# First full version of the two-layer GNN kernel in raw Bass: node tables, edge loop with merged scatter-adds, and a dense pair-count attention pass

A Trainium2 kernel in raw Bass, reviewed for correctness before it was run.

## The reference

~~~python
import numpy as np
import jax
import jax.numpy as jnp
def _softmax(x, axis=-1):
    return jax.nn.softmax(x, axis=axis)
def _gelu(x):
    return jax.nn.gelu(x, approximate=True)
def _silu(x):
    return jax.nn.silu(x)
def _sigmoid(x):
    return jax.nn.sigmoid(x)
def _layernorm(x, axis=-1, eps=1e-05):
    m = jnp.mean(x, axis=axis, keepdims=True)
    v = jnp.var(x, axis=axis, keepdims=True)
    return (x - m) / jnp.sqrt(v + eps)
def _scatter_add(tgt, idx, src, axis=0):
    return tgt.at[idx].add(src)
def _segment_sum(src, seg, n):
    return jax.ops.segment_sum(src, seg, n)
kernel_name = 'mk_gnn_preln_d2_gnn_r32_e9fbed'
def setup_inputs(seed: int=0):
    np.random.seed(seed)
    _w = jnp.asarray
    def _rec_inputs():
        import jax
        import jax.numpy as jnp
        _gk = jax.random.key(seed)
        x = -0.0005121 + 1.001 * jax.random.normal(jax.random.fold_in(_gk, 1), (3125, 64), jnp.float32)
        src = jax.random.randint(jax.random.fold_in(_gk, 2), (100000,), 0, 3125, jnp.int32)
        dst = jnp.minimum((3125 * jax.random.uniform(jax.random.fold_in(_gk, 3), (100000,)) ** 2.0).astype(jnp.int32), 99999)
        _o = jnp.argsort(dst, stable=True)
        src = src[_o]
        dst = dst[_o]
        edge_weight = jax.random.uniform(jax.random.fold_in(_gk, 12), (100000,), jnp.float32, 0.0, 0.999998)
        return (x, src, dst, edge_weight)
    x, src, dst, edge_weight = _rec_inputs()
    def _L0_gnn_setup():
        import jax, jax.numpy as jnp
        import numpy as np
        N_NODES = 50000
        N_EDGES = 25000
        D_FEAT = 64
        HIDDEN = 128
        def _ebm(edge_input, t, W1, b1, Wt, bt, W2, b2):
            t_emb = jax.nn.silu(t[:, None] * Wt + bt)
            h = jax.nn.silu(edge_input @ W1 + t_emb + b1)
            return h @ W2 + b2
        key = jax.random.key(seed)
        ks = jax.random.split(key, 8)
        x = jax.random.normal(ks[0], (N_NODES, D_FEAT), dtype=jnp.float32)
        edge_index = jax.random.randint(ks[1], (2, N_EDGES), 0, N_NODES, dtype=jnp.int64)
        t = jax.random.uniform(ks[2], (N_EDGES,), dtype=jnp.float32)
        s1 = 1.0 / np.sqrt(2 * D_FEAT)
        s2 = 1.0 / np.sqrt(HIDDEN)
        W1 = jax.random.normal(ks[3], (2 * D_FEAT, HIDDEN), dtype=jnp.float32) * s1
        b1 = jnp.zeros((HIDDEN,), dtype=jnp.float32)
        Wt = jax.random.normal(ks[4], (1, HIDDEN), dtype=jnp.float32)
        bt = jnp.zeros((HIDDEN,), dtype=jnp.float32)
        W2 = jax.random.normal(ks[5], (HIDDEN, 2 * D_FEAT), dtype=jnp.float32) * s2
        b2 = jnp.zeros((2 * D_FEAT,), dtype=jnp.float32)
        return {'x': x, 'edge_index': edge_index, 't': t, 'W1': W1, 'b1': b1, 'Wt': Wt, 'bt': bt, 'W2': W2, 'b2': b2}
    _L0_gnn_all = _L0_gnn_setup()
    _L0_gnn_in = {k: v for k, v in _L0_gnn_all.items() if k in ('W1', 'b1', 'Wt', 'bt', 'W2', 'b2')}
    del _L0_gnn_all
    def _L1_gnn_setup():
        import jax, jax.numpy as jnp
        import numpy as np
        N_NODES = 50000
        N_EDGES = 25000
        IN_DIM = 64
        OUT_DIM = 64
        ALPHA = 0.2
        key = jax.random.key(seed)
        k1, k2, k3, k4 = jax.random.split(key, 4)
        x = jax.random.normal(k1, (N_NODES, IN_DIM), dtype=jnp.float32)
        edge_index = jax.random.randint(k2, (2, N_EDGES), 0, N_NODES, dtype=jnp.int64)
        W = jax.random.normal(k3, (OUT_DIM, IN_DIM), dtype=jnp.float32) * (1.0 / np.sqrt(IN_DIM))
        a = jax.random.normal(k4, (1, 2 * OUT_DIM), dtype=jnp.float32) * (1.0 / np.sqrt(2 * OUT_DIM))
        return {'x': x, 'edge_index': edge_index, 'W': W, 'a': a}
    _L1_gnn_all = _L1_gnn_setup()
    _L1_gnn_in = {k: v for k, v in _L1_gnn_all.items() if k in ('W', 'a')}
    del _L1_gnn_all
    return {'x': x, 'src': src, 'dst': dst, 'edge_weight': edge_weight, 'L0_gnn_W1': _L0_gnn_in['W1'], 'L0_gnn_b1': _L0_gnn_in['b1'], 'L0_gnn_Wt': _L0_gnn_in['Wt'], 'L0_gnn_bt': _L0_gnn_in['bt'], 'L0_gnn_W2': _L0_gnn_in['W2'], 'L0_gnn_b2': _L0_gnn_in['b2'], 'L1_gnn_W': _L1_gnn_in['W'], 'L1_gnn_a': _L1_gnn_in['a']}
def reference(x, src, dst, edge_weight, L0_gnn_W1, L0_gnn_b1, L0_gnn_Wt, L0_gnn_bt, L0_gnn_W2, L0_gnn_b2, L1_gnn_W, L1_gnn_a):
    import jax
    import jax.numpy as jnp
    def _L0_gnn_ref(x, edge_index, t, W1, b1, Wt, bt, W2, b2):
        import jax, jax.numpy as jnp
        import numpy as np
        N_NODES = 50000
        N_EDGES = 25000
        D_FEAT = 64
        HIDDEN = 128
        def _ebm(edge_input, t, W1, b1, Wt, bt, W2, b2):
            t_emb = jax.nn.silu(t[:, None] * Wt + bt)
            h = jax.nn.silu(edge_input @ W1 + t_emb + b1)
            return h @ W2 + b2
        row, col = (edge_index[0], edge_index[1])
        edge_input = jnp.concatenate([x[row], x[col]], axis=1)
        edge_output = _ebm(edge_input, t, W1, b1, Wt, bt, W2, b2)
        d = edge_output.shape[1] // 2
        src_update = edge_output[:, :d]
        tgt_update = edge_output[:, d:]
        update = jnp.concatenate([src_update, tgt_update], axis=0)
        idx = jnp.concatenate([row, col], axis=0)
        return jax.ops.segment_sum(update, idx, num_segments=x.shape[0])
    def _L1_gnn_ref(x, edge_index, W, a):
        import jax, jax.numpy as jnp
        import numpy as np
        N_NODES = 50000
        N_EDGES = 25000
        IN_DIM = 64
        OUT_DIM = 64
        ALPHA = 0.2
        num_nodes = x.shape[0]
        h = x @ W.T
        src, dst = (edge_index[0], edge_index[1])
        a_src = a[0, :OUT_DIM]
        a_dst = a[0, OUT_DIM:]
        e = jax.nn.leaky_relu(h[src] @ a_src + h[dst] @ a_dst, ALPHA)
        seg_max = jax.ops.segment_max(e, src, num_segments=num_nodes)
        exp_e = jnp.exp(e - seg_max[src])
        denom = jax.ops.segment_sum(exp_e, src, num_segments=num_nodes)
        attention = exp_e / denom[src]
        h_prime = jax.ops.segment_sum(attention[:, None] * h[src], dst, num_segments=num_nodes)
        return jax.nn.elu(h_prime)
    edge_index = jnp.stack([src, dst])
    h = jnp.maximum(_layernorm(x, axis=-1), 0.0)
    x = x + _L0_gnn_ref(h, edge_index, edge_weight, L0_gnn_W1, L0_gnn_b1, L0_gnn_Wt, L0_gnn_bt, L0_gnn_W2, L0_gnn_b2)
    h = jnp.maximum(_layernorm(x, axis=-1), 0.0)
    x = x + _L1_gnn_ref(h, edge_index, L1_gnn_W, L1_gnn_a)
    return x
_drawn_inputs = setup_inputs
def setup_inputs(seed=0):
    import zlib
    import numpy as np
    out = dict(_drawn_inputs(seed))
    spreads = {'L0_gnn_b1': (0.0, 0.1), 'L0_gnn_bt': (0.0, 0.1), 'L0_gnn_b2': (0.0, 0.1)}
    factors = {'L1_gnn_a': 8.0}
    for name, (base, spread) in spreads.items():
        noise = np.random.default_rng([zlib.crc32(name.encode()), seed]).standard_normal(out[name].shape)
        drawn = base * np.exp(spread * noise) if base else spread * noise
        out[name] = jnp.asarray(drawn.astype(out[name].dtype))
    for name, factor in factors.items():
        out[name] = (out[name] * factor).astype(out[name].dtype)
    return out
~~~

## The kernel

A first version; none has passed the check yet.

The kernel computes both pre-norm graph layers on one core. It builds per-node halves of the first MLP layer, gathers them per edge, and merges duplicate keys inside each 125-edge column with an equality-matrix matmul. Unique rows are then added into DRAM accumulators while a table of (src, dst) multiplicities is counted. The attention layer runs densely over that table: a masked row max, exp, weighting by multiplicity, and a PSUM accumulation over 25 source tiles, followed by ELU and the residual. Ordering inside each block is by hand-placed semaphores, with the edge loop software-pipelined over two buffers.

~~~python
from contextlib import ExitStack
import numpy as np
import concourse.bass as bass
from concourse import mybir
P = 128
F32 = mybir.dt.float32
I32 = mybir.dt.int32
ALU = mybir.AluOpType
ACT = mybir.ActivationFunctionType
AX_X = mybir.AxisListType.X
EPS = 1e-5
SLOPE = 0.2
FAR = 1e30
BANK = 512
def build(nc, x, src, dst, edge_weight, W1, b1, Wt, bt, W2, b2, W, a, identity, below, spare, out):
    N, D = x.shape
    E = src.shape[0]
    H = W1.shape[1]
    NT = (N + P - 1) // P
    REST = N - (NT - 1) * P
    EP = max(k for k in range(1, P + 1) if E % k == 0)
    ET = E // EP
    U = 4
    G = ET // U
    R = G // 2
    W_ROW = H + 1
    assert ET == U * G and G == 2 * R and U * H == BANK and U * EP <= BANK and R >= 3 and 2 * D == H
    acc_src = nc.dram_tensor("acc_src", (N + EP, W_ROW), F32, kind="Internal").ap()
    acc_dst = nc.dram_tensor("acc_dst", (N + EP, W_ROW), F32, kind="Internal").ap()
    pairs = nc.dram_tensor("pairs", (N * N + EP, 1), F32, kind="Internal").ap()
    table_p = nc.dram_tensor("table_p", (N, H), F32, kind="Internal").ap()
    table_q = nc.dram_tensor("table_q", (N, H), F32, kind="Internal").ap()
    def rows(t):
        return P if t < NT - 1 else REST
    with ExitStack() as ctx:
        def sb(name, shape, dt=F32):
            return ctx.enter_context(nc.sbuf_tensor(name, shape, dt))
        def sem(name):
            return ctx.enter_context(nc.semaphore(name))
        ident = sb("ident", [P, P])
        x_sb = sb("x_sb", [P, NT, D])
        w2_sb = sb("w2_sb", [H, 2 * D])
        b2_row = sb("b2_row", [P, 2 * D])
        w_sb = sb("w_sb", [D, D])
        a_row = sb("a_row", [P, 2 * D])
        stats = sb("stats", [P, NT, 6])
        mean_var = sb("mean_var", [P, NT, 2])
        std = sb("std", [P, NT, 1])
        rstd = sb("rstd", [P, NT, 1])
        h_sb = sb("h_sb", [P, NT, D])
        psum = [ctx.enter_context(nc.psum_tensor(f"ps{i}", [P, BANK], F32)) for i in range(8)]
        loaded = sem("loaded")
        dve_step = sem("dve_step")
        zeros_set = sem("zeros_set")
        tail_set = sem("tail_set")
        zeroed = sem("zeroed")
        std_ready = sem("std_ready")
        var_ready = sem("var_ready")
        h_ready = sem("h_ready")
        hT_ready = sem("hT_ready")
        hT_used = sem("hT_used")
        pq_ready = sem("pq_ready")
        pq_copied = sem("pq_copied")
        stored = [sem("stored_0"), sem("stored_1")]
        class Chain:
            def __init__(self):
                self.n = 0
            def __call__(self, eng, ins):
                self.n += 1
                ins.then_inc(dve_step, 1)
                eng.wait_ge(dve_step, self.n)
        chain = Chain()
        def layer_norm(dve, step, rows_in, which):
            for t in range(NT):
                last = dve.bn_stats(stats[:, t, :], rows_in[:, t, :])
            step(dve, last)
            for t in range(NT):
                last = dve.bn_aggr(mean_var[:, t, :], stats[:, t, :])
            step(dve, last)
            dve.tensor_scalar(mean_var[:, :, 1:2], mean_var[:, :, 1:2], EPS, None,
                              ALU.add).then_inc(var_ready, 1)
            dve.wait_ge(std_ready, 1 + which)
            step(dve, dve.reciprocal(rstd[:, :, :], std[:, :, :]))
            step(dve, dve.tensor_tensor(h_sb[:, :, :], rows_in[:, :, :],
                                        mean_var[:, :, 0:1].to_broadcast([P, NT, D]), ALU.subtract))
            step(dve, dve.tensor_tensor(h_sb[:, :, :], h_sb[:, :, :],
                                        rstd[:, :, :].to_broadcast([P, NT, D]), ALU.mult))
            dve.tensor_scalar(h_sb[:, :, :], h_sb[:, :, :], 0.0, None, ALU.max).then_inc(h_ready, 1)
        with ExitStack() as early:
            def esb(name, shape, dt=F32):
                return early.enter_context(nc.sbuf_tensor(name, shape, dt))
            zeros = esb("zeros", [P, N])
            w1a = esb("w1a", [D + 1, H])
            w1b = esb("w1b", [D, H])
            hT = esb("hT", [D + 1, NT, P])
            pq = esb("pq", [P, 2, 2, H])
            with nc.Block() as block:
                def copy_pq(dve, t):
                    dve.wait_ge(pq_ready, t + 1)
                    if t >= 2:
                        dve.wait_ge(stored[t % 2], 32 * (t // 2))
                    dve.tensor_copy(pq[:, t % 2, :, :].rearrange("p a h -> p (a h)"),
                                    psum[2 + t % 2][:, 0:2 * H]).then_inc(pq_copied, 1)
                @block.sync
                def _(sp):
                    full = (NT - 1) * P
                    sp.wait_ge(tail_set, 1)
                    loads = [
                        (x_sb[:, 0:NT - 1, :], x[0:full, :].rearrange("(t p) d -> p t d", p=P)),
                        (x_sb[0:REST, NT - 1, :], x[full:N, :]),
                        (ident[:, :], identity),
                        (w1a[0:D, :], W1[0:D, :]),
                        (w1a[D:D + 1, :], b1.rearrange("(o n) -> o n", o=1)),
                        (w1b[:, :], W1[D:2 * D, :]),
                        (w2_sb[:, :], W2),
                        (b2_row[:, :], b2.rearrange("(o n) -> o n", o=1).to_broadcast([P, 2 * D])),
                        (w_sb[:, :], W),
                        (a_row[:, :], a.to_broadcast([P, 2 * D])),
                    ]
                    for to, of in loads:
                        sp.dma_start(to, of).then_inc(loaded, 16)
                    assert len(loads) == 10
                    for t in range(NT):
                        n = rows(t)
                        sp.wait_ge(pq_copied, t + 1)
                        sp.dma_start(table_p[t * P:t * P + n, :], pq[0:n, t % 2, 0, :]).then_inc(stored[t % 2], 16)
                        sp.dma_start(table_q[t * P:t * P + n, :], pq[0:n, t % 2, 1, :]).then_inc(stored[t % 2], 16)
                    sp.wait_ge(stored[0], 32 * ((NT + 1) // 2))
                    sp.wait_ge(stored[1], 32 * (NT // 2))
                @block.gpsimd
                def _(pool):
                    pool.memset(zeros[:, :], 0.0).then_inc(zeros_set, 1)
                @block.scalar
                def _(act):
                    act.wait_ge(zeros_set, 1)
                    n = 0
                    for k in range(N // EP):
                        act.dma_start(pairs[k * EP * N:(k + 1) * EP * N, :].rearrange("(p c) o -> p (c o)", p=EP),
                                      zeros[0:EP, :]).then_inc(zeroed, 16)
                        n += 1
                    for acc in (acc_src, acc_dst):
                        for k in range((N + EP) // EP):
                            act.dma_start(acc[k * EP:(k + 1) * EP, :], zeros[0:EP, 0:W_ROW]).then_inc(zeroed, 16)
                            n += 1
                    act.dma_start(pairs[N * N:N * N + EP, :], zeros[0:EP, 0:1]).then_inc(zeroed, 16)
                    n += 1
                    act.wait_ge(var_ready, 1)
                    nc.scalar.activation(std[:, :, :], mean_var[:, :, 1:2], ACT.Sqrt).then_inc(std_ready, 1)
                    act.wait_ge(zeroed, 16 * n)
                @block.vector
                def _(dve):
                    dve.memset(x_sb[:, NT - 1, :], 0.0).then_inc(tail_set, 1)
                    dve.memset(hT[D:D + 1, :, :], 1.0)
                    dve.wait_ge(loaded, 160)
                    layer_norm(dve, chain, x_sb, 0)
                    for t in range(NT):
                        dve.wait_ge(hT_ready, t + 1)
                        dve.tensor_copy(hT[0:D, t, :], psum[t % 2][0:D, 0:P]).then_inc(hT_used, 1)
                        if t >= 1:
                            copy_pq(dve, t - 1)
                    copy_pq(dve, NT - 1)
                @block.tensor
                def _(pe):
                    pe.wait_ge(loaded, 160)
                    pe.wait_ge(h_ready, 1)
                    for t in range(NT + 1):
                        if t < NT:
                            if t >= 2:
                                pe.wait_ge(hT_used, t - 1)
                            pe.transpose(psum[t % 2][0:D, 0:P], h_sb[:, t, :], ident[:, :]).then_inc(hT_ready, 1)
                        if t >= 1:
                            u = t - 1
                            pe.wait_ge(hT_used, u + 1)
                            if u >= 2:
                                pe.wait_ge(pq_copied, u - 1)
                            pe.matmul(psum[2 + u % 2][:, 0:H], hT[:, u, :], w1a[:, :], start=True, stop=True)
                            pe.matmul(psum[2 + u % 2][:, H:2 * H], hT[0:D, u, :], w1b[:, :],
                                      start=True, stop=True).then_inc(pq_ready, 1)
        with ExitStack() as mid:
            def msb(name, shape, dt=F32):
                return mid.enter_context(nc.sbuf_tensor(name, shape, dt))
            src_all = msb("src_all", [EP, ET], I32)
            dst_all = msb("dst_all", [EP, ET], I32)
            t_all = msb("t_all", [EP, ET])
            wt_row = msb("wt_row", [EP, H])
            bt_row = msb("bt_row", [EP, H])
            lower = msb("lower", [EP, EP])
            spare_sb = msb("spare_sb", [EP, 3])
            key_i = msb("key_i", [EP, 2, 2, U], I32)
            key_f = msb("key_f", [EP, 2, 3, U])
            temb = msb("temb", [EP, 2, U, H])
            t_now = msb("t_now", [EP, 2, U])
            rows_p = msb("rows_p", [EP, 2, U, H])
            rows_q = msb("rows_q", [EP, 2, U, H])
            equal = msb("equal", [EP, 2, 6, U, EP])
            counts = msb("counts", [EP, 2, 6, U])
            move = msb("move", [EP, 2, 3, U])
            to_row = msb("to_row", [EP, 2, 3, U], I32)
            hid = msb("hid", [EP, 2, U, H])
            sums = msb("sums", [EP, 2, 2, U, W_ROW])
            counted = msb("counted", [EP, 2, U])
            edges_loaded = sem("edges_loaded")
            keys_ready = sem("keys_ready")
            temb_in = sem("temb_in")
            temb_out = sem("temb_out")
            keys_turned = sem("keys_turned")
            equal_ready = sem("equal_ready")
            rows_ready = sem("rows_ready")
            pre_ready = sem("pre_ready")
            hid_ready = sem("hid_ready")
            summed = sem("summed")
            sums_ready = sem("sums_ready")
            fetched = [sem("fetched_0"), sem("fetched_1")]
            added_src = sem("added_src")
            added_dst = sem("added_dst")
            added_pair = sem("added_pair")
            key_step = sem("key_step")
            pre_step = sem("pre_step")
            KEY_STEPS = 7
            def rounds(eng, work):
                work(0)
                with eng.Fori(1, R - 1) as r:
                    work(r)
                work(R - 1)
            def known(r, n):
                return isinstance(r, int) and r == n
            with nc.Block() as block:
                @block.sync
                def _(sp):
                    for to, of in (
                        (src_all[:, :], src.rearrange("(p i) -> p i", p=EP)),
                        (dst_all[:, :], dst.rearrange("(p i) -> p i", p=EP)),
                        (t_all[:, :], edge_weight.rearrange("(p i) -> p i", p=EP)),
                        (wt_row[:, :], Wt.to_broadcast([EP, H])),
                        (bt_row[:, :], bt.rearrange("(o n) -> o n", o=1).to_broadcast([EP, H])),
                        (lower[:, :], below),
                        (spare_sb[:, :], spare),
                    ):
                        sp.dma_start(to, of).then_inc(edges_loaded, 16)
                @block.gpsimd
                def _(pool):
                    def fetch(r, q):
                        g = r * 2 + q
                        pool.wait_ge(keys_ready, g + 1)
                        if not known(r, 0):
                            pool.wait_ge(hid_ready, g - 1)
                        for u in range(U):
                            for k, table, to in ((0, table_p, rows_p), (1, table_q, rows_q)):
                                pool.indirect_dma_start(
                                    to[:, q, u, :], None, table,
                                    bass.IndirectOffsetOnAxis(ap=key_i[:, q, k, u:u + 1], axis=0),
                                ).then_inc(fetched[q], 16)
                    def add(r, q):
                        g = r * 2 + q
                        pool.wait_ge(rows_ready, g + 1)
                        pool.wait_ge(sums_ready, g + 1)
                        for u in range(U):
                            for k, (onto, rows_in, done) in enumerate((
                                (acc_src, sums[:, q, 0, u, :], added_src),
                                (acc_dst, sums[:, q, 1, u, :], added_dst),
                                (pairs, counted[:, q, u:u + 1], added_pair),
                            )):
                                if not (known(r, 0) and q == u == 0):
                                    pool.wait_ge(done, (g * U + u) * 16)
                                pool.indirect_dma_start(
                                    onto, bass.IndirectOffsetOnAxis(ap=to_row[:, q, k, u:u + 1], axis=0),
                                    rows_in, None, compute_op=ALU.add,
                                ).then_inc(done, 16)
                    fetch(0, 0)
                    def work(r):
                        fetch(r, 1)
                        add(r, 0)
                        if not known(r, R - 1):
                            fetch(r + 1, 0)
                        add(r, 1)
                    rounds(pool, work)
                    for done in (added_src, added_dst, added_pair):
                        pool.wait_ge(done, 16 * ET)
                @block.vector
                def _(dve):
                    dve.wait_ge(edges_loaded, 7 * 16)
                    def keys(r, q):
                        g = r * 2 + q
                        def step(k, ins):
                            ins.then_inc(key_step, 1)
                            dve.wait_ge(key_step, g * KEY_STEPS + k)
                        cols = bass.ds(r * (2 * U) + q * U, U)
                        if not (isinstance(r, int) and r == 0):
                            for done in (added_src, added_dst, added_pair):
                                dve.wait_ge(done, (g - 1) * (U * 16))
                            dve.wait_ge(summed, g - 1)
                        dve.tensor_copy(key_i[:, q, 0, :], src_all[:, cols])
                        dve.tensor_copy(key_i[:, q, 1, :], dst_all[:, cols])
                        step(1, dve.tensor_copy(t_now[:, q, :], t_all[:, cols]))
                        dve.tensor_copy(key_f[:, q, 0:2, :], key_i[:, q, :, :]).then_inc(keys_ready, 1)
                        for u in range(U):
                            last = dve.scalar_tensor_tensor(temb[:, q, u, :], wt_row[:, :], t_now[:, q, u:u + 1],
                                                            bt_row[:, :], ALU.mult, ALU.add)
                        last.then_inc(temb_in, 1)
                        dve.wait_ge(temb_in, g + 1)
                        step(2, dve.scalar_tensor_tensor(key_f[:, q, 2, :], key_f[:, q, 0, :], float(N),
                                                         key_f[:, q, 1, :], ALU.mult, ALU.add))
                        dve.tensor_tensor(move[:, q, :, :], spare_sb[:, :].unsqueeze(2).to_broadcast([EP, 3, U]),
                                          key_f[:, q, :, :], ALU.subtract)
                        dve.wait_ge(keys_turned, g + 1)
                        for k in range(2):
                            last = dve.tensor_tensor(
                                equal[:, q, k, :, :],
                                psum[2 * k + q][0:EP, 0:U * EP].rearrange("p (u e) -> p u e", u=U),
                                key_f[:, q, k, :].unsqueeze(2).to_broadcast([EP, U, EP]), ALU.is_equal)
                        last.then_inc(equal_ready, 1)
                        dve.wait_ge(equal_ready, g + 1)
                        dve.tensor_tensor(equal[:, q, 2, :, :], equal[:, q, 0, :, :], equal[:, q, 1, :, :], ALU.mult)
                        step(3, dve.tensor_tensor(
                            equal[:, q, 3:5, :, :].rearrange("p k u e -> p (k u) e"),
                            equal[:, q, 0:2, :, :].rearrange("p k u e -> p (k u) e"),
                            lower[:, :].unsqueeze(1).to_broadcast([EP, 2 * U, EP]), ALU.mult))
                        step(4, dve.tensor_tensor(equal[:, q, 5, :, :], equal[:, q, 3, :, :], equal[:, q, 1, :, :],
                                                  ALU.mult))
                        step(5, dve.tensor_reduce(counts[:, q, :, :].rearrange("p k u -> p (k u)"),
                                                  equal[:, q, :, :, :].rearrange("p k u e -> p (k u) e"),
                                                  AX_X, ALU.add))
                        step(6, dve.scalar_tensor_tensor(move[:, q, :, :], counts[:, q, 3:6, :], 0.5,
                                                         move[:, q, :, :], ALU.is_gt, ALU.mult))
                        dve.tensor_tensor(to_row[:, q, :, :], move[:, q, :, :], key_f[:, q, :, :], ALU.add)
                        dve.tensor_copy(sums[:, q, :, :, H], counts[:, q, 0:2, :])
                        step(7, dve.tensor_copy(counted[:, q, :], counts[:, q, 2, :]))
                        dve.sem_inc(rows_ready, 1)
                    def before_silu(r, q):
                        g = r * 2 + q
                        dve.wait_ge(fetched[q], (r + 1) * (2 * U * 16))
                        dve.tensor_tensor(rows_p[:, q, :, :], rows_p[:, q, :, :], rows_q[:, q, :, :],
                                          ALU.add).then_inc(pre_step, 1)
                        dve.wait_ge(pre_step, g + 1)
                        dve.wait_ge(temb_out, g + 1)
                        dve.tensor_tensor(rows_p[:, q, :, :], rows_p[:, q, :, :], temb[:, q, :, :],
                                          ALU.add).then_inc(pre_ready, 1)
                    keys(0, 0)
                    def work(r):
                        keys(r, 1)
                        before_silu(r, 0)
                        if not known(r, R - 1):
                            keys(r + 1, 0)
                        before_silu(r, 1)
                    rounds(dve, work)
                @block.scalar
                def _(act):
                    def silu_time(r, q):
                        g = r * 2 + q
                        act.wait_ge(temb_in, g + 1)
                        nc.scalar.activation(temb[:, q, :, :], temb[:, q, :, :], ACT.Silu).then_inc(temb_out, 1)
                    def silu_hidden(r, q):
                        g = r * 2 + q
                        act.wait_ge(pre_ready, g + 1)
                        if not known(r, 0):
                            act.wait_ge(summed, g - 1)
                        nc.scalar.activation(hid[:, q, :, :], rows_p[:, q, :, :], ACT.Silu).then_inc(hid_ready, 1)
                    def take_sums(r, q):
                        g = r * 2 + q
                        act.wait_ge(summed, g + 1)
                        if not known(r, 0):
                            act.wait_ge(added_src, (g - 1) * (U * 16))
                            act.wait_ge(added_dst, (g - 1) * (U * 16))
                        for k in range(2):
                            last = nc.scalar.copy(sums[:, q, k, :, 0:H],
                                                  psum[4 + 2 * k + q][0:EP, :].rearrange("p (u h) -> p u h", u=U))
                        last.then_inc(sums_ready, 1)
                    silu_time(0, 0)
                    def work(r):
                        silu_time(r, 1)
                        silu_hidden(r, 0)
                        take_sums(r, 0)
                        if not known(r, R - 1):
                            silu_time(r + 1, 0)
                        silu_hidden(r, 1)
                        take_sums(r, 1)
                    rounds(act, work)
                @block.tensor
                def _(pe):
                    def turn_keys(r, q):
                        g = r * 2 + q
                        pe.wait_ge(keys_ready, g + 1)
                        for k in range(2):
                            for u in range(U):
                                last = pe.transpose(psum[2 * k + q][0:EP, u * EP:(u + 1) * EP],
                                                    key_f[:, q, k, u:u + 1].to_broadcast([EP, EP]),
                                                    ident[0:EP, 0:EP])
                        last.then_inc(keys_turned, 1)
                    def sum_equal(r, q):
                        g = r * 2 + q
                        pe.wait_ge(equal_ready, g + 1)
                        pe.wait_ge(hid_ready, g + 1)
                        if not known(r, 0):
                            pe.wait_ge(sums_ready, g - 1)
                        for k in range(2):
                            for u in range(U):
                                last = pe.matmul(psum[4 + 2 * k + q][0:EP, u * H:(u + 1) * H],
                                                 equal[:, q, k, u, :], hid[:, q, u, :], start=True, stop=True)
                        last.then_inc(summed, 1)
                    turn_keys(0, 0)
                    def work(r):
                        turn_keys(r, 1)
                        sum_equal(r, 0)
                        if not known(r, R - 1):
                            turn_keys(r + 1, 0)
                        sum_equal(r, 1)
                    rounds(pe, work)
        x1 = sb("x1", [P, NT, D])
        hh = sb("hh", [P, NT, D])
        from_src = sb("from_src", [P, NT])
        nodes_summed = sem("nodes_summed")
        sT_ready = sem("sT_ready")
        sT_used = sem("sT_used")
        up_ready = sem("up_ready")
        up_used = sem("up_used")
        NP = NT * P
        CH = [(c, min(BANK, NP - c)) for c in range(0, NP, BANK)]
        late = ctx.enter_context(ExitStack())
        s2_row = sb("s2_row", [P, NP])
        with ExitStack() as back:
            def bsb(name, shape, dt=F32):
                return back.enter_context(nc.sbuf_tensor(name, shape, dt))
            s_sb = bsb("s_sb", [P, 2, NT, W_ROW])
            sT = bsb("sT", [P, 2, 2, P])
            h2T = bsb("h2T", [D, NT, P])
            hhT = bsb("hhT", [D, NP])
            wT = bsb("wT", [D, D])
            a_col = bsb("a_col", [D, 1])
            a_rep = bsb("a_rep", [D, P])
            scored = bsb("scored", [P, NT, D])
            tails_set = sem("tails_set")
            col_loaded = sem("col_loaded")
            rep_ready = sem("rep_ready")
            wT_ready = sem("wT_ready")
            wT_used = sem("wT_used")
            h2T_ready = sem("h2T_ready")
            h2T_used = sem("h2T_used")
            hh_ready = sem("hh_ready")
            hh_used = sem("hh_used")
            hhT_ready = sem("hhT_ready")
            hhT_used = sem("hhT_used")
            s2_ready = sem("s2_ready")
            s2_used = sem("s2_used")
            with nc.Block() as block:
                @block.sync
                def _(sp):
                    full = (NT - 1) * P
                    sp.wait_ge(tails_set, 1)
                    for k, acc in enumerate((acc_src, acc_dst)):
                        sp.dma_start(s_sb[:, k, 0:NT - 1, :],
                                     acc[0:full, :].rearrange("(t p) w -> p t w", p=P)).then_inc(nodes_summed, 16)
                        sp.dma_start(s_sb[0:REST, k, NT - 1, :], acc[full:N, :]).then_inc(nodes_summed, 16)
                    sp.dma_start(a_col[:, :], a[0:1, D:2 * D].rearrange("o d -> d o"),
                                 allow_slow_non_contiguous=True).then_inc(col_loaded, 16)
                @block.vector
                def _(dve):
                    dve.memset(s_sb[:, :, NT - 1, :], 0.0).then_inc(tails_set, 1)
                    dve.wait_ge(nodes_summed, 64)
                    for t in range(NT):
                        dve.wait_ge(up_ready, t + 1)
                        chain(dve, dve.tensor_tensor(x1[:, t, :], psum[2 + t % 2][:, 0:D], x_sb[:, t, :], ALU.add))
                        dve.sem_inc(up_used, 1)
                        for k in range(2):
                            chain(dve, dve.scalar_tensor_tensor(
                                x1[:, t, :], b2_row[:, k * D:(k + 1) * D], s_sb[:, k, t, H:H + 1], x1[:, t, :],
                                ALU.mult, ALU.add))
                    layer_norm(dve, chain, x1, 1)
                    dve.wait_ge(col_loaded, 16)
                    dve.tensor_copy(a_rep[:, :], a_col[:, 0:1].to_broadcast([D, P])).then_inc(rep_ready, 1)
                    dve.wait_ge(wT_ready, 1)
                    dve.tensor_copy(wT[:, :], psum[4][0:D, 0:D]).then_inc(wT_used, 1)
                    for t in range(NT):
                        dve.wait_ge(h2T_ready, t + 1)
                        dve.tensor_copy(h2T[:, t, :], psum[t % 2][0:D, 0:P]).then_inc(h2T_used, 1)
                    for t in range(NT):
                        dve.wait_ge(hh_ready, t + 1)
                        dve.tensor_copy(hh[:, t, :], psum[2 + t % 2][:, 0:D]).then_inc(hh_used, 1)
                    dve.wait_ge(hh_used, NT)
                    chain(dve, dve.tensor_tensor(scored[:, :, :], hh[:, :, :],
                                                 a_row[:, 0:D].unsqueeze(1).to_broadcast([P, NT, D]), ALU.mult))
                    chain(dve, dve.tensor_reduce(from_src[:, :], scored[:, :, :], AX_X, ALU.add))
                @block.scalar
                def _(act):
                    for t in range(NT):
                        act.wait_ge(sT_ready, t + 1)
                        if t >= 2:
                            act.wait_ge(up_ready, t - 1)
                        nc.scalar.copy(sT[:, t % 2, :, :], psum[t % 2][:, 0:2 * P].rearrange("p (k n) -> p k n", k=2))\
                            .then_inc(sT_used, 1)
                    act.wait_ge(var_ready, 2)
                    nc.scalar.activation(std[:, :, :], mean_var[:, :, 1:2], ACT.Sqrt).then_inc(std_ready, 1)
                    for c, (lo, n) in enumerate(CH):
                        act.wait_ge(hhT_ready, c + 1)
                        nc.scalar.copy(hhT[:, lo:lo + n], psum[4 + c % 2][0:D, 0:n]).then_inc(hhT_used, 1)
                    for c, (lo, n) in enumerate(CH):
                        act.wait_ge(s2_ready, c + 1)
                        nc.scalar.copy(s2_row[:, lo:lo + n], psum[6 + c % 2][:, 0:n]).then_inc(s2_used, 1)
                @block.tensor
                def _(pe):
                    pe.wait_ge(nodes_summed, 64)
                    for t in range(NT + 1):
                        if t < NT:
                            if t >= 2:
                                pe.wait_ge(sT_used, t - 1)
                            for k in range(2):
                                last = pe.transpose(psum[t % 2][:, k * P:(k + 1) * P], s_sb[:, k, t, 0:H], ident[:, :])
                            last.then_inc(sT_ready, 1)
                        if t >= 1:
                            u = t - 1
                            pe.wait_ge(sT_used, u + 1)
                            if u >= 2:
                                pe.wait_ge(up_used, u - 1)
                            for k in range(2):
                                last = pe.matmul(psum[2 + u % 2][:, 0:D], sT[:, u % 2, k, :],
                                                 w2_sb[:, k * D:(k + 1) * D], start=(k == 0), stop=(k == 1))
                            last.then_inc(up_ready, 1)
                    pe.transpose(psum[4][0:D, 0:D], w_sb[:, :], ident[0:D, 0:D]).then_inc(wT_ready, 1)
                    pe.wait_ge(h_ready, 2)
                    for t in range(NT):
                        if t >= 2:
                            pe.wait_ge(h2T_used, t - 1)
                        pe.transpose(psum[t % 2][0:D, 0:P], h_sb[:, t, :], ident[:, :]).then_inc(h2T_ready, 1)
                    pe.wait_ge(wT_used, 1)
                    pe.wait_ge(h2T_used, NT)
                    for t in range(NT):
                        if t >= 2:
                            pe.wait_ge(hh_used, t - 1)
                        pe.matmul(psum[2 + t % 2][:, 0:D], h2T[:, t, :], wT[:, :], start=True, stop=True)\
                            .then_inc(hh_ready, 1)
                    for c, (lo, n) in enumerate(CH):
                        if c >= 2:
                            pe.wait_ge(hhT_used, c - 1)
                        pe.matmul(psum[4 + c % 2][0:D, 0:n], wT[:, :],
                                  h2T[:, :, :].rearrange("d t p -> d (t p)")[:, lo:lo + n], start=True, stop=True)\
                            .then_inc(hhT_ready, 1)
                    pe.wait_ge(rep_ready, 1)
                    for c, (lo, n) in enumerate(CH):
                        pe.wait_ge(hhT_used, c + 1)
                        if c >= 2:
                            pe.wait_ge(s2_used, c - 1)
                        pe.matmul(psum[6 + c % 2][:, 0:n], a_rep[:, :], hhT[:, lo:lo + n], start=True, stop=True)\
                            .then_inc(s2_ready, 1)
        cnt = sb("cnt", [P, 2, N])
        score = sb("score", [P, 2, N])
        best = sb("best", [P, 2, 4])
        total = sb("total", [P, 2, 2])
        gain = sb("gain", [P, 2, D])
        low = sb("low", [D, NP])
        act_out = sb("act_out", [D, NP])
        y = sb("y", [P, NT, D])
        cnt_loaded = [sem("cnt_loaded_0"), sem("cnt_loaded_1")]
        best_ready = sem("best_ready")
        weights_ready = sem("weights_ready")
        gain_ready = sem("gain_ready")
        spread = sem("spread")
        low_ready = sem("low_ready")
        exp_ready = sem("exp_ready")
        elu_ready = sem("elu_ready")
        yT_ready = sem("yT_ready")
        y_ready = sem("y_ready")
        scored_all = sem("scored_all")
        lrelu_ready = sem("lrelu_ready")
        written = sem("written")
        CN = [(lo, min(BANK, N - lo)) for lo in range(0, N, BANK)]
        assert len(CN) <= 7
        with nc.Block() as block:
            @block.sync
            def _(sp):
                for t in range(NT):
                    n = rows(t)
                    if t >= 2:
                        sp.wait_ge(gain_ready, t - 1)
                    sp.dma_start(cnt[0:n, t % 2, :],
                                 pairs[t * P * N:(t * P + n) * N, :].rearrange("(p d) o -> p (d o)", p=n))\
                        .then_inc(cnt_loaded[t % 2], 16)
                full = (NT - 1) * P
                sp.wait_ge(y_ready, NT)
                sp.dma_start(out[0:full, :].rearrange("(t p) d -> p t d", p=P), y[:, 0:NT - 1, :]).then_inc(written, 16)
                sp.dma_start(out[full:N, :], y[0:REST, NT - 1, :]).then_inc(written, 16)
                sp.wait_ge(written, 32)
            @block.vector
            def _(dve):
                def largest(t):
                    n, q = rows(t), t % 2
                    dve.wait_ge(cnt_loaded[q], 16 * (t // 2 + 1))
                    if t >= 2:
                        dve.wait_ge(spread, t - 1)
                    chain(dve, dve.tensor_scalar(score[0:n, q, :], cnt[0:n, q, :], 0.0, -FAR, ALU.is_equal, ALU.mult))
                    chain(dve, dve.tensor_tensor_reduce(score[0:n, q, :], score[0:n, q, :], s2_row[0:n, 0:N], 1.0,
                                                        -3.0 * FAR, ALU.add, ALU.max, best[0:n, q, 0:1]))
                    chain(dve, dve.tensor_tensor(best[0:n, q, 1:2], best[0:n, q, 0:1], from_src[0:n, t:t + 1], ALU.add))
                    chain(dve, dve.tensor_scalar(best[0:n, q, 2:3], best[0:n, q, 1:2], -SLOPE, None, ALU.mult))
                    dve.scalar_tensor_tensor(best[0:n, q, 3:4], best[0:n, q, 1:2], -1.0, best[0:n, q, 2:3],
                                             ALU.mult, ALU.min).then_inc(best_ready, 1)
                def leaky(t):
                    n, q = rows(t), t % 2
                    dve.wait_ge(scored_all, t + 1)
                    dve.scalar_tensor_tensor(score[0:n, q, :], score[0:n, q, :], SLOPE, score[0:n, q, :],
                                             ALU.mult, ALU.max).then_inc(lrelu_ready, 1)
                def weigh(t):
                    n, q = rows(t), t % 2
                    dve.wait_ge(weights_ready, t + 1)
                    chain(dve, dve.tensor_tensor_reduce(score[0:n, q, :], score[0:n, q, :], cnt[0:n, q, :], 1.0,
                                                        0.0, ALU.mult, ALU.add, total[0:n, q, 0:1]))
                    chain(dve, dve.tensor_scalar(total[0:n, q, 0:1], total[0:n, q, 0:1], 0.5, None, ALU.max))
                    chain(dve, dve.reciprocal(total[0:n, q, 1:2], total[0:n, q, 0:1]))
                    dve.tensor_scalar(gain[0:n, q, :], hh[0:n, t, :], total[0:n, q, 1:2], None,
                                      ALU.mult).then_inc(gain_ready, 1)
                largest(0)
                leaky(0)
                for t in range(NT):
                    if t + 1 < NT:
                        largest(t + 1)
                    weigh(t)
                    if t + 1 < NT:
                        leaky(t + 1)
                dve.wait_ge(spread, NT)
                dve.memset(act_out[:, N:NP], 0.0)
                for c, (lo, n) in enumerate(CN):
                    dve.tensor_scalar(low[:, lo:lo + n], psum[c][0:D, 0:n], 0.0, None, ALU.min).then_inc(low_ready, 1)
                for c, (lo, n) in enumerate(CN):
                    dve.wait_ge(exp_ready, c + 1)
                    chain(dve, dve.tensor_scalar(low[:, lo:lo + n], low[:, lo:lo + n], -1.0, None, ALU.add))
                    dve.scalar_tensor_tensor(act_out[:, lo:lo + n], psum[c][0:D, 0:n], 0.0, low[:, lo:lo + n],
                                             ALU.max, ALU.add).then_inc(elu_ready, 1)
                for t in range(NT):
                    dve.wait_ge(yT_ready, t + 1)
                    dve.tensor_tensor(y[:, t, :], psum[t % 2][:, 0:D], x1[:, t, :], ALU.add).then_inc(y_ready, 1)
            @block.scalar
            def _(act):
                for t in range(NT):
                    n, q = rows(t), t % 2
                    act.wait_ge(best_ready, t + 1)
                    nc.scalar.activation(score[0:n, q, :], score[0:n, q, :], ACT.Identity,
                                         bias=from_src[0:n, t:t + 1]).then_inc(scored_all, 1)
                    act.wait_ge(lrelu_ready, t + 1)
                    nc.scalar.activation(score[0:n, q, :], score[0:n, q, :], ACT.Exp, bias=best[0:n, q, 3:4])\
                        .then_inc(weights_ready, 1)
                for c, (lo, n) in enumerate(CN):
                    act.wait_ge(low_ready, c + 1)
                    nc.scalar.activation(low[:, lo:lo + n], low[:, lo:lo + n], ACT.Exp).then_inc(exp_ready, 1)
            @block.tensor
            def _(pe):
                for t in range(NT):
                    n, q = rows(t), t % 2
                    pe.wait_ge(gain_ready, t + 1)
                    for c, (lo, m) in enumerate(CN):
                        last = pe.matmul(psum[c][0:D, 0:m], gain[0:n, q, :], score[0:n, q, lo:lo + m],
                                         start=(t == 0), stop=(t == NT - 1))
                    last.then_inc(spread, 1)
                pe.wait_ge(elu_ready, len(CN))
                for t in range(NT):
                    if t >= 2:
                        pe.wait_ge(y_ready, t - 1)
                    pe.transpose(psum[t % 2][:, 0:D], act_out[:, t * P:(t + 1) * P], ident[0:D, 0:D])\
                        .then_inc(yT_ready, 1)
INPUTS = ["x", "src", "dst", "edge_weight", "L0_gnn_W1", "L0_gnn_b1", "L0_gnn_Wt", "L0_gnn_bt", "L0_gnn_W2",
          "L0_gnn_b2", "L1_gnn_W", "L1_gnn_a"]
def constants(N, E):
    rows = max(k for k in range(1, P + 1) if E % k == 0)
    p = np.arange(rows)
    return {
        "identity": np.eye(P, dtype=np.float32),
        "below": np.tril(np.ones((rows, rows), np.float32), -1),
        "spare": np.stack([N + p, N + p, N * N + p], 1).astype(np.float32),
    }
def kernel(**inputs):
    import concourse.bacc as bacc
    from concourse.bass_utils import run_bass_kernel_spmd
    arrays = {name: np.ascontiguousarray(inputs[name]) for name in INPUTS}
    N, D = arrays["x"].shape
    arrays |= constants(N, arrays["src"].shape[0])
    nc = bacc.Bacc("TRN2", target_bir_lowering=False, num_devices=1)
    feeds, args = {}, []
    for name, value in arrays.items():
        feeds[f"in_{name}"] = value
        args.append(nc.dram_tensor(f"in_{name}", value.shape, mybir.dt.from_np(value.dtype), kind="ExternalInput").ap())
    args.append(nc.dram_tensor("out_x", (N, D), F32, kind="ExternalOutput").ap())
    build(nc, *args)
    got = run_bass_kernel_spmd(nc, [feeds], core_ids=[0])
    return got.results[0]["out_x"]
~~~

## The check

The check is the build for the chip, then a run in the instruction-level simulator with its race detector on. The run must end, and the outputs must be finite and agree with the reference within bounds. The ways it can end:

A. it passes
B. a data race: two accesses to the same memory (SBUF, PSUM or DRAM) that nothing orders, a PSUM bank conflict among them
C. a semaphore race: a wait that different increments can meet, or an increment or clear that is not ordered with a wait and can change what the wait sees
D. deadlock or hang: instructions wait on each other for ever, whether the build finds the cycle, the simulator stops, or the run times out
E. NaN or inf turns up in an output or on the way
F. wrong values: finite, but they differ from the reference by more than the check allows
G. a read of memory that was never written or still holds another tile's data, or an access out of bounds
H. the build refuses the kernel: no space, an operand or instruction that the hardware rules do not allow, or a check of the builder such as low-precision accumulation
I. the chip stops the program with an error

## The review, before the run

Sizes: N=3125, NT=25, REST=53, EP=125, ET=800, G=200, R=100. All asserts hold. The eight PSUM tensors fill PSUM exactly. The final phase needs roughly 125 KB of SBUF per partition, which fits.

**Scatter-adds.** The Trainium skill's DMA page says destination rows must be unique within one accumulating DMA and that nothing orders two accumulates on the same bytes.
- Uniqueness: `lower` is e<p, so every non-first duplicate has `counts[3:6] > 0.5` and moves to `N+p` or `N*N+p`. These are distinct per partition and inside the `+EP` padding.
- Order: `pool.wait_ge(done, (g * U + u) * 16)` serialises each table. The last wait is 16*800, equal to the increments.
- Exactness: the largest pair index is 9,765,749, below 2^24, so the fp32 key arithmetic and the int32 cast are exact.

**Edge-loop reuse (buffer q, previous user g-2).**
- `to_row`, `counted` and `sums`: `wait_ge(done, (g - 1) * (U * 16))` covers add(g-2).
- `equal`: `wait_ge(summed, g - 1)`.
- `key_i`: before_silu(g-2) comes earlier in DVE order and waited on `fetched`.
- `rows_p`/`rows_q`: fetch waits `hid_ready >= g-1`. This also keeps new `fetched[q]` increments from meeting an old wait.
- `temb`: temb_out, then pre_ready, hid_ready and summed, close both the read and write hazards.
- `hid`: `summed >= g-1`. PSUM 4–7: `sums_ready >= g-1`. PSUM 0–3: keys_ready(g) follows equal_ready(g-2).
- ACT writes columns 0:H of `sums` and DVE writes column H. They touch disjoint bytes.
- `key_step` rises seven times per call, matching `KEY_STEPS`.

**Deadlock.** keys2 needs add0 and sum0. These need before_silu0, which DVE issues first, and fetch1 and turn1, which need only keys1. Advancing every index by two keeps this pattern. The peeled rounds 0 and 99 drop exactly the absent waits.

**First block.** `loaded` is 10*16=160. `stored` totals 32*13 and 32*12. Zero fills number 25+52+1=78, all waited. The x tail is zeroed before its partial load through `tail_set`. The ones row of `hT` precedes every `hT_used` increment in DVE order.

**Node block.** `nodes_summed` is 64. `sT` reuse is held by `up_ready`. PSUM 2/3 passes from the update to `hh` behind `h_ready >= 2`, and PSUM 4 passes behind `wT_used`.

**Attention block.** `cnt` reloads wait `gain_ready >= t-1`. `score`, `gain` and `best` reuse waits `spread >= t-1`. There are seven column chunks in banks 0–6, with `start=(t == 0)` and no other writer during accumulation. ELU reads follow `spread >= 25`. The final transposes reuse banks 0/1 only after `elu_ready >= 7`.

**PSUM flags.** Several `start=True` matmuls share one bank at different columns. Each is complete in itself. The PSUM page says the flag clears written bits, not data, so nothing is lost. Every PSUM region that is read was fully written.

**Numerics.** Masked scores are -1e30, then -2e29 after the leaky step, and exp gives 0. The row max is leaky of the max, which is valid because leaky is monotone. A node with outgoing edges has a sum of about 1 or more, and `ALU.max` with 0.5 guards an empty row. The b2 term uses accumulated degree, and b1 enters once through the ones row. LayerNorm uses biased variance plus EPS.

**Uninitialised reads.** None found: `act_out[:, N:NP]` is set, the `s_sb` tails are zeroed, and both accumulators include zeroed spare rows.

**Least trust.** The last `s2_row` copy on ACT has no consumer wait in its block: nothing waits for the final `s2_used`. DVE reads `s2_row` in the next block, and PE reuses bank 6 there. For DVE's read of `s2_row` this depends on the Block exit draining engines as well as synchronising sequencers. A drain is the expected behaviour, and freeing SBUF between blocks depends on it too. The second doubt is builder acceptance of register-valued waits in `Fori`, the stride-0 transpose input, `tensor_tensor_reduce` arguments, and the one-element-row indirect accumulate into a 9.7-million-row table.

Chances: A 62%, B 9%, C 3%, D 4%, E 2%, F 6%, G 2%, H 11%, I 1%.

Forecast: A

## The result

The version passed the check.

## Why

The run passed, so each risky ordering held in it. No variant with a part left out is shown. Each statement below of what a change would do is reasoned from the code and was not run.

**Merged scatter-adds.** Each indirect add sends 125 rows, and two rows of one DMA must not name the same destination. `lower` holds ones for e<p, so `counts[:, q, 3:6, :]` counts the earlier partitions with the same key. `ALU.is_gt` against 0.5 then sends every row but the first to its own spare row. The equality matrix is symmetric, so `equal[:, q, k, u, :]` serves as `lhsT` without a transpose. The first row therefore carries the full sum of its key. A `lower` that included the diagonal would send every row to the spare area and leave the tables at zero.

**Order between adds.** `pool.wait_ge(done, (g * U + u) * 16)` lets each table have one add in flight. Because that count never mixes two adds, the waits of DVE and ACT at `(g - 1) * (U * 16)` cannot be met early. For g=2 the value is 64, exactly the four adds of group 0. A wait one add too low would leave two read-modify-writes of one table open together.

**Index arithmetic.** The largest row of `pairs` is 3125*3125 + 124 = 9,765,749, below 2^24. The fp32 product, sum, difference and conversion to I32 are therefore exact.

**The two edge buffers.** Group g reuses the slots of g-2.
- `equal` is held by `dve.wait_ge(summed, g - 1)`.
- `rows_p` and `rows_q` are held by `pool.wait_ge(hid_ready, g - 1)`.
- `key_i` is held by DVE order: `before_silu` of g-2 waited on `fetched[q]` before `keys` of g is issued.

Each parity has its own `fetched` semaphore. The fetch of g cannot start until the `fetched` wait of g-2 is past. One semaphore for both parities would have let one group's increments fill the other's count.

**One increment for several writes.** `rows_ready` is raised after the wait of step 7, which belongs to the `counted` copy. The writes of `to_row` and of column H of `sums` come earlier in the same DVE queue and carry no increment. They rest on in-order completion, and the check accepted this.

**Progress.** In code order DVE issues `keys(r, 1)` before `before_silu(r, 0)`, and `keys(r + 1, 0)` after it. `keys(r + 1, 0)` waits for `summed` and the adds of group 2r. Those need the `before_silu` already issued and no later DVE work, so these waits close no cycle.

**Attention pass.** `dve.wait_ge(spread, t - 1)` guards `score`, and it transitively guards `gain` and `best`. `sp.wait_ge(gain_ready, t - 1)` guards `cnt`. Banks 0–6 accumulate over 25 tiles with no other writer. Banks 0 and 1 are written again only after `pe.wait_ge(elu_ready, len(CN))`.

**Block boundaries.** PE's highest wait on `s2_used` is 5, at c=6, so no wait on `s2_used` covers the copies of chunks 5 and 6. DVE reads `s2_row` in the next block and itself never waits on `s2_used`. The pass shows that the Block exit orders these accesses in the simulator, but not by what mechanism.

The evidence does not give the margin of the values. It also does not show whether any node without outgoing edges occurred. Such a row is safe by the code: its scores equal its maximum, exp gives 1, and the multiply by `cnt` makes it 0.

## On a chip

The simulator pass leaves open the exact Sqrt, Silu and Exp values on silicon: the Trainium skill's page "ScalarE: Activation LUTs" describes activation functions as table fits and gives measured errors for exp and sqrt, and the margin of the check is not shown. It also leaves open whether the Block exit waits on a chip for ACT's last two `s2_row` copies to finish. That doubt rests on the code, and nothing shown settles it.

## The review in hindsight

The forecast of A was right. The deciding step was the pair of checks on the scatter-adds: every duplicate goes to a distinct spare row, and `pool.wait_ge(done, (g * U + u) * 16)` leaves one add per table in flight. Closing the two-buffer reuses removed the other large risk.

The place it trusted least was also well chosen, since that hand-over has no semaphore of its own. The count there was slightly short. It speaks of "the last `s2_row` copy", but `pe.wait_ge(s2_used, c - 1)` reaches only 5 of 7, so nobody waits for the last two increments, and DVE, which reads `s2_row`, waits on none of the seven.

One numeric sentence is too broad: "exp gives 0" holds for masked entries of a row that has edges. In an empty row every score equals the row maximum, so exp gives 1. It is the multiply by `cnt` that clears the row, and `ALU.max` with 0.5 only keeps the reciprocal finite. Neither point changed the outcome.

The review kept 11% for a build refusal over operand forms such as the stride-0 transpose input and register-valued waits in `Fori`. The build accepted them all.

## What to carry to other kernels

When a kernel adds rows into DRAM with indirect accumulating DMAs, check two things separately: that no destination repeats inside one DMA, and that the next add to the same table waits for the full count of the one before. In a loop with two buffers, write down for each buffer the line or lines that make group g wait for every reader of g-2, and put real numbers into them. At each block boundary, list the increments of compute instructions that the consumer in the next block has not waited for, itself or through another engine, because those hand-overs rest on the block exit.
